# A change to a kernel

A Trainium2 kernel in raw Bass. Each change is traced through the code before it is run; then its result is given, and at the end why.

## The inputs

From the reference program:

~~~python
kernel_name = 'mk_decoder_preln_d2_seqx_r4_ca5b38'
~~~

The reference program's inputs, by name, type and shape:

~~~text
x: float32 [8, 112, 512]
ctx_2048: float32 [8, 375, 512]
mask_Bx1xSxS_fk0: float32 [8, 1, 112, 112]
mask_BxS2_bk0: bool [8, 375]
L0_attn_Wq: float32 [512, 32, 64]
L0_attn_bq: float32 [32, 64]
L0_attn_Wk: float32 [512, 8, 64]
L0_attn_bk: float32 [8, 64]
L0_attn_Wv: float32 [512, 8, 64]
L0_attn_bv: float32 [8, 64]
L0_attn_Wo: float32 [32, 64, 512]
L0_attn_bo: float32 [512]
L0_attn_sinks: float32 [32]
L0_xattn_Wq: float32 [512, 512]
L0_xattn_Wk: float32 [512, 512]
L0_xattn_Wv: float32 [512, 512]
L0_xattn_Wo: float32 [512, 512]
L0_xattn_gate: float32 [1, 32, 1, 1]
L0_ffn_router_logits: float32 [512, 8]
L0_ffn_gating_einsum: float32 [8, 2, 512, 512]
L0_ffn_linear: float32 [8, 512, 512]
L0_ffn_per_expert_scale: float32 [8]
L0_ffn_router_scale: float32 [512]
L1_attn_Wq: float32 [2048, 512]
L1_attn_Wk_down: float32 [64, 512]
L1_attn_Wk_up: float32 [512, 64]
L1_attn_Wv_down: float32 [96, 512]
L1_attn_Wv_up: float32 [512, 96]
L1_attn_k_anchor: float32 [512]
L1_attn_v_anchor: float32 [512]
L1_attn_Wo: float32 [512, 2048]
L1_ffn_amp_w: float32 [512, 512]
L1_ffn_amp_b: float32 [512]
L1_ffn_ph_w: float32 [512, 512]
L1_ffn_ph_b: float32 [512]
L1_ffn_ent_w: float32 [2, 512, 2048]
L1_ffn_ent_b: float32 [2, 2048]
L1_ffn_ent_pw: float32 [2, 2048, 512]
L1_ffn_ent_pb: float32 [2, 512]
L1_ffn_path_w: float32 [2, 2, 512, 512]
L1_ffn_path_b: float32 [2, 2, 512]
L1_ffn_phase: float32 [2, 2, 512]
L1_ffn_ln3_g: float32 [2, 512]
L1_ffn_ln3_b: float32 [2, 512]
L1_ffn_ln4_g: float32 [2, 512]
L1_ffn_ln4_b: float32 [2, 512]
~~~

## The kernel

This version passes the check below. Parts that the changes do not touch are left out, as marked.

~~~python
from contextlib import ExitStack
import numpy as np
import concourse.bass as bass
from concourse import mybir
F32 = mybir.dt.float32
U8 = mybir.dt.uint8
U32 = mybir.dt.uint32
ALU = mybir.AluOpType
ACT = mybir.ActivationFunctionType
AX = mybir.AxisListType
NBATCH = 8
S = 112
D = 512
SC = 375
KC = 125
UB = 2
NU = NBATCH // UB
# ... lines 18 to 31 left out
    def up(self, name, key, by=1):
        self.n[name] = self.n.get(name, 0) + by
        assert (name, key) not in self.value, (name, key)
        self.value[name, key] = self.n[name]
        return self.of(name), by
    def landed(self, name, key):
        return self.up(name, key, 16)
    def at(self, name, key):
        return (self.of(name), 0) if self.counting else (self.of(name), self.counted[name, key])
# ... lines 41 to 45 left out
    def wait_ge(self, sem, value):
        if value > self.seen.get(sem.name, 0):
            self.seen[sem.name] = value
            self.e.wait_ge(sem, value)
class Counted:
    def then_inc(self, *a):
        return self
    def wait_ge(self, *a, **k):
        return self
    indirect_dma_start = matmul = transpose = activation = tensor_tensor = tensor_scalar = scalar_tensor_tensor = wait_ge
    tensor_reduce = tensor_copy = bn_stats = bn_aggr = reciprocal = memset = dma_start = wait_ge
def spread(main, fill, cost):
    out, spent, k = [], 0.0, 0
    every = sum(cost(s) for s in main) / max(1e-9, sum(cost(s) for s in fill)) if fill else 0.0
    due = 0.0
    for s in main:
        out.append(s)
        spent += cost(s)
        while k < len(fill) and due + cost(fill[k]) * every / 2 <= spent:
            out.append(fill[k])
            due += cost(fill[k]) * every
            k += 1
    return out + fill[k:]
CST = {}
def constants():
    parts = []
    def add(name, a):
        at = sum(p.shape[1] for p in parts)
# ... lines 74 to 78 left out
    rot = np.zeros((128, 128), f)
# ... lines 80 to 88 left out
    c0, s0 = np.cos(ang), np.sin(ang)
# ... lines 90 to 105 left out
    spread = np.zeros((128, 512), f)
# ... lines 107 to 122 left out
NCOL = 92
ROWS = {"bv": (0, 512), "bo": (512, 512), "sinks": (1024, 32), "gate": (1056, 32), "pes": (1088, 8),
        "vanch": (1096, 512)}
NROW = 1608
# ... lines 127 to 133 stand in the diff
        "r5": 2.6, "t5": 0.4, "v5": 2.6, "ent": 1.75, "eb": 0.9}
def cost(step):
    return COST.get(step[0], 0.0)
def rows(st, bs):
    return [("stats", st, b) for b in bs] + [("scale", st, b) for b in bs] + [("turn", st, b) for b in bs]
def expert_rows(bs):
    out = [("scale", 2, bs[0])]
    for b in bs[1:]:
        out += [("scale", 2, b), ("turn", 2, b - 1)]
# ... lines 143 to 157 stand in the diff
    for c in range(4):
        for which in range(2):
            out.append(("pj", u, c, which))
            if behind:
                out.append(("rt", *behind))
            behind = (u, c, which)
    return out + [("rt", *behind)]
# ... lines 165 to 193 left out
        for k, step in ((1, ("xd", b)), (3, ("xr", b)), (4, ("xb", b)), (5, ("xw", b))):
# ... lines 195 to 199 left out
def cross():
    out, gaps = [], attendx()
    for b in range(NBATCH):
        fill = context(b + 1) + [("load", "ct", b + 2)] * (b + 2 < NBATCH) + [("vx", b + 1)] if b + 1 < NBATCH else [("load", "we", 0)]
        if b % UB == 0 and b // UB + 1 < NU:
            nxt = rows(1, (b + 2, b + 3)) + projectx(b // UB + 1)
            fill, nxt = fill + nxt[:len(nxt) // 2], nxt[len(nxt) // 2:]
        elif b // UB + 1 < NU:
            fill = fill + nxt
# ... lines 209 to 278 left out
def build_order():
    out = [("load", "x", 0), ("load", "cst", 0), ("load", "w0kv", 0), ("load", "x", 1)]
    out += [("load", "w0q", n) for n in range(4)] + [("load", "w0o", 0), ("load", "x", 2), ("load", "x", 3), ("load", "fill", 0)]
# ... lines 282 to 290 stand in the diff
    out += [("mix", 0), ("get", 4), ("mix", 1), ("get", 5)] + rows(3, (0, 1)) + [("mix", 2), ("get", 6), ("mix", 3), ("get", 7)] + project1(0)[:6]
    out += spread(project1(0)[6:], [("mix", b) for b in range(4, NBATCH)], lambda s: 1.0)
    for u in range(NU):
        fill = rows(3, (2 * u + 2, 2 * u + 3)) + project1(u + 1) if u + 1 < NU else []
        out += spread(attend1(u), fill, cost)
# ... lines 296 to 327 left out
def psum_use(step, late):
    k, a = step[0], step[1:]
    if k == "turn":
        at = {0: ALL if a[1] < 2 else ANY, 1: ANY if a[1] < 2 else LOW, 2: LOW, 3: ALL if a[1] < 2 else ANY, 4: (5, 6, 7),
              5: (4 + a[1] % 2,)}[a[0]]
        return at, 1, [("xT", a)]
    if k in ("kq0", "kq1", "ku"):
        return ALL if k == "kq0" and a[0] == 0 else ANY, 1, [("rope_in", (k, *a))]
# ... lines 336 to 348 stand in the diff
    if k == "td":
        return ANY, 1, [("td", a)]
    anyx = LOW if late else ANY
    if k == "pj":
        return anyx, 1, [("pj", a)]
# ... lines 354 to 403 left out
    bank, past = {}, {}
    taken, frees = [-1] * 8, [None] * 8
    late = False
    for n, step in enumerate(order):
# ... lines 408 to 413 left out
        bank[step] = got
# ... lines 415 to 419 left out
RSIZE = 18784
LQS, LOS = [1, 2, 6, 8], [0, 3, 4, 9]
GROUPS = [(0, 1, 2), (3, 4, 9), (6, 7, 8)]
def program(nc, a, out):
    with ExitStack() as ctx:
        def sb(name, shape, dt=F32):
            return ctx.enter_context(nc.sbuf_tensor(name, shape, dt))
        sems = Sems(lambda name: ctx.enter_context(nc.semaphore(name)))
        up, at, landed = sems.up, sems.at, sems.landed
        order = build_order()
        bank_of, past_of = place(order)
        PS = ctx.enter_context(nc.psum_tensor("PS", [128, 8, 512], F32))
        x = sb("x", [128, NBATCH, D])
        xT = sb("xT", [128, 4, NBATCH * S])
        W = sb("W", [128, WSLOTS, 2048])
        R = sb("R", [128, RSIZE])
        cst = sb("cst", [128, NCST])
        col = sb("col", [128, NCOL])
        row = sb("row", [128, NROW])
        st = sb("st", [128, NBATCH, 6])
        mv = sb("mv", [128, NBATCH, 2])
        rstd = sb("rstd", [128, NBATCH])
        veps = sb("veps", [128, NBATCH])
# ... lines 443 to 449 stand in the diff
        sums = sb("sums", [128, 2, 64])
        rT = sb("rT", [32, 2, S])
        ss8 = sb("ss8", [128, 8])
        wr2 = sb("wr2", [128, 4, 8])
        ls = sb("ls", [128, 3, 3, 8])
# ... lines 455 to 461 left out
        def RW(name, hi=S):
            at_, n = ROWS[name]
            return row[0:hi, at_:at_ + n]
        ident = C("ident")
        place_ = [0]
        def carve(n):
            o = place_[0]
            place_[0] += n
            assert place_[0] <= RSIZE, place_[0]
            return R[:, o:o + n]
        def by4(t):
            return t.rearrange("p (c n) -> p c n", c=4)
# ... lines 474 to 479 left out
        Wv = W[:, 5, :].rearrange("p (k n) -> p k n", k=4)
        Wo = W[:, 6:10, :].rearrange("p a (t n) -> p (a t) n", n=D)
        Q, K, V = [], [], []
# ... lines 483 to 496 stand in the diff
        QM, KX, VX, KcT = [], [], [], []
        QM.append(carve(8 * UT).rearrange("p (c a n) -> p c a n", c=4, a=2))
        KX.append(by4(carve(4 * UT)))
# ... lines 500 to 532 left out
        rt = R[:, RSIZE - 8 * D - 24 * 64:RSIZE - 8 * D].rearrange("p (z n) -> p z n", z=24)
# ... lines 534 to 585 left out
        def bcol(c):
            return slice(c * S, (c + 1) * S)
        slot_of, slot_past, last_of = {}, {}, [None, None]
        for n, step in enumerate([s for s in order if s[0] == "scale" and s[1] != 2]):
# ... lines 590 to 617 left out
        pt_slot = {s: n % 3 for n, s in enumerate(pts)}
# ... lines 619 to 625 left out
        def out_of(step, which):
            return at(("even_out", "odd_out")[which % 2], step)
        def tensor(e, w):
            def bank(step):
                for ev in past_of[step]:
                    w.wait_ge(*at(*ev))
                return bank_of[step][0]
            def turn(st_, b):
# ... lines 634 to 640 left out
            def turnh(n, l, part, b):
# ... lines 642 to 646 left out
            def rows_of(st_, u):
                for i in range(UB):
                    w.wait_ge(*at("xT", (st_, u * UB + i)))
                return slice(u * UT, (u + 1) * UT)
            def kq0(u, c):
# ... lines 652 to 659 left out
                o.then_inc(*up("proj", ("kq0", u, c)))
            def vp0(u, i):
# ... lines 662 to 666 left out
                o.then_inc(*up("proj", ("vp0", u, i)))
            def s0(u, n):
                bank(("s0", u, n))
                i, g, z = n // 2, n % 2, u % 2
                for j in range(4):
                    w.wait_ge(*at("rope", ("kq0", u, g)))
                    w.wait_ge(*at("rope", ("kq0", u, 2 + 4 * g + j)))
                    for ab in range(2):
                        for r in range(4):
                            ro = slice(32 * r, 32 * r + 32)
                            o = e.matmul(PS[0:S, r, bcol(j)], Q[z][ro, 4 * g + j, ab, bcol(i)], K[z][ro, g, ab, bcol(i)],
                                         start=ab == 0, stop=ab == 1)
# ... lines 679 to 714 stand in the diff
                tok = rows_of(1, u)
                w.wait_ge(*at(f"d_q{which}", "wx"))
                for k in range(4):
                    o = e.matmul(PS[:, m, 0:UT], Wx[which][:, k, c * 128:(c + 1) * 128], xT[:, k, tok], start=k == 0,
                                 stop=k == 3)
                o.then_inc(*up("proj", ("pj", u, c, which)))
            def rot(u, c, which):
                m = bank(("rt", u, c, which))
                w.wait_ge(*at("pj", (u, c, which)))
                e.matmul(PS[:, m, 0:UT], C("rot"), RT[:, rt_slot[u, c, which], 0, :], start=True, stop=True).then_inc(
                    *up("proj", ("rt", u, c, which)))
            def vx(b):
# ... lines 727 to 731 left out
                o.then_inc(*up("proj", ("vx", b)))
            def ck(b, c):
# ... lines 734 to 739 left out
                o.then_inc(*up("context", ("ck", b, c)))
            def cv(b, t):
# ... lines 742 to 747 left out
                o.then_inc(*up("context", ("cv", b, t)))
            def xs(b, c):
                bank(("xs", b, c))
                z, i = (b // UB) % 2, b % UB
                w.wait_ge(*at("qm", (b // UB, c)))
# ... lines 753 to 822 left out
            def route():
# ... lines 824 to 904 left out
            def p1(u, n, r):
# ... lines 906 to 911 left out
            def v1(u, n, r):
# ... lines 913 to 921 left out
            def o1(u, n, h):
# ... lines 923 to 943 left out
            def t5(b):
# ... lines 945 to 948 left out
                t.then_inc(*up("p_turned", ("t5", b)))
            def v5(b):
# ... lines 951 to 954 left out
                o.then_inc(*up("values", ("v5", b)))
# ... lines 956 to 976 left out
            def prod(n, l, part, b):
                m = bank(("prod", n, l, part, b))
                w.wait_ge(*at("xT", ("h", n)))
                if part == 0:
                    w.wait_ge(*out_of(("wc", l, 2), 2))
                    w.wait_ge(*out_of(("wc", l, 3), 3))
                else:
                    w.wait_ge(*at("paths", l))
                wk = W[:, 8 + l if part == 0 else 1 + l, :].rearrange("p (k n) -> p k n", k=4)
# ... lines 986 to 992 stand in the diff
                  "eb": eb, "amp": amp, "prod": prod}
            for step in order:
                if step[0] in do:
                    do[step[0]](*step[1:])
        def vector(e, w):
            steps_done = [0]
            def own():
                steps_done[0] += 1
                return up("v_own", steps_done[0])
            def settled():
                w.wait_ge(*at("v_own", steps_done[0]))
            def stats(st_, b):
# ... lines 1005 to 1010 left out
            def scale(st_, b):
                if st_ == 2:
                    w.wait_ge(*at("values", ("xv", 6, 3, 1)))
# ... lines 1014 to 1016 left out
                e.tensor_scalar(normed(st_, b), x[0:S, b, :], mv[0:S, b, 0:1], rstd[0:S, b:b + 1],
                                ALU.subtract, ALU.mult).then_inc(*up("xn", (st_, b)))
            def rope_in(k, u, c):
# ... lines 1020 to 1027 left out
                e.scalar_tensor_tensor(two(T4[:, 1, :]), B, bb, over(C(sin), UB), ALU.add, ALU.mult).then_inc(
                    *up("rope_half", (k, u, c)))
                e.scalar_tensor_tensor(two(T4[:, 2, :]), B, bb, over(C(cos), UB), ALU.add, ALU.mult)
                e.scalar_tensor_tensor(two(T4[:, 3, :]), A, ba, over(C(sin), UB), ALU.add, ALU.mult).then_inc(
# ... lines 1032 to 1075 stand in the diff
                e.tensor_tensor(x[0:S, b, :], x[0:S, b, :], PS[0:S, bank_of[step][0], :], ALU.add).then_inc(*up("x", step))
            def w0(u, n):
                b = u * UB + n // 2
                add(("w0", u, n), b, at("x", ("w0", u, n - 1)) if n % 2 else at("bo", b))
            def rot(u, c, which):
                r, m = rt_slot[u, c, which], bank_of["rt", u, c, which][0]
                w.wait_ge(*at("proj", ("rt", u, c, which)))
# ... lines 1083 to 1086 left out
            def ck(b, c):
                if c % 2:
                    w.wait_ge(*at("context", ("ck", b, c)))
                    e.tensor_copy(KcT[b % 2][:, c, :], PS[:, bank_of["ck", b, c][0], 0:SC]).then_inc(
                        *up("odd_out", ("ck", b, c)))
            def cv(b, t):
                if t % 2:
                    w.wait_ge(*at("context", ("cv", b, t)))
                    w.wait_ge(*at("zeros", f"c{b % 2}"))
                    e.tensor_copy(pairs(Vc[b % 2][0:KC, t, :]), by_pair(PS[0:KC, bank_of["cv", b, t][0], :])).then_inc(
                        *up("odd_out", ("cv", b, t)))
            def xm(b, c, piece):
                v3 = SX[0:S, c % 2, :].rearrange("p (h n) -> p h n", h=8)
                sm = sx[0:S, c % 2]
                if piece == 0:
                    w.wait_ge(*at("scores", ("xs", b, c)))
                    w.wait_ge(*at("d_mask", 0))
                    e.tensor_tensor(SX[0:S, c % 2, :].rearrange("p (r a n) -> p r a n", r=4, a=2),
                                    PS[0:S, 0:4, 0:2 * S].rearrange("p r (a n) -> p r a n", a=2),
                                    MK[0:S, b, :].unsqueeze(1).unsqueeze(1).to_broadcast([S, 4, 2, S]), ALU.add).then_inc(
                        *up("masked", (b, c)))
                elif piece == 1:
                    w.wait_ge(*at("masked", (b, c)))
                    e.tensor_reduce(sm[:, 0, :], v3, AX.X, ALU.max).then_inc(*up("own_max", (b, c)))
                elif piece == 3:
                    w.wait_ge(*at("sexp", (b, c)))
                    e.tensor_reduce(sums[0:S, b % 2, 8 * c:8 * c + 8], v3, AX.X, ALU.add).then_inc(*up("own_sum", (b, c)))
# ... lines 1114 to 1130 left out
                    e.tensor_copy(px_of[s][0:S, :], PS[0:S, bank_of[s][0], 0:448]).then_inc(*up("odd_out", s))
# ... lines 1132 to 1135 left out
                    e.tensor_copy(px_of[s][0:KC, :], PS[0:KC, bank_of[s][0], 0:448]).then_inc(*up("odd_out", s))
            def xd(b):
# ... lines 1138 to 1140 left out
                sm = sums[0:S, b % 2, :]
# ... lines 1142 to 1156 left out
            def route():
# ... lines 1158 to 1225 left out
                e.tensor_tensor(r8(17), ranks, experts8(base[0:S]), ALU.add).then_inc(*up("slots", 0))
# ... lines 1227 to 1298 left out
            def s1(u, n):
                m, zz = bank_of["s1", u, n][0], n % 2
                sm = ls[0:S, n % 3]
# ... lines 1302 to 1311 left out
            def p1(u, n, r):
                sm = ls[0:S, n % 3]
# ... lines 1314 to 1318 left out
                    e.tensor_copy(LP[0:S, lp_slot["p1", u, n, r], :], PS[0:S, bank_of["p1", u, n, r][0], 0:448]).then_inc(
                        *up("odd_out", ("p1", u, n, r)))
            def v1(u, n, r):
                sm = ls[0:S, n % 3]
# ... lines 1323 to 1328 left out
            def o1(u, n, h):
                if h:
                    w.wait_ge(*at("o_turned", ("o1", u, n, h)))
                    e.tensor_copy(LOT[:, 4 * h:4 * h + 4, :], by4(PS[:, bank_of["o1", u, n, h][0], 0:448])).then_inc(
                        *up("odd_out", ("o1", u, n, h)))
# ... lines 1334 to 1386 left out
            def wc(l):
                w.wait_ge(*at("product", (l, 15)))
                for m in (1, 3):
                    e.tensor_copy(W[:, 8 + l, m * 512:(m + 1) * 512], PS[:, m, :]).then_inc(*up("odd_out", ("wc", l, m)))
# ... lines 1391 to 1397 left out
            def wave(b):
                s_, c_ = wave_room(b)
                wave_end(H[0:S, b, :], s_, c_, ("w", b)).then_inc(*up("cos_sin", b))
            def paths(l):
                p0_, p1_ = (W[:, n + l, :].rearrange("p (k n) -> p k n", k=4) for n in (1, 5))
                m0, m1 = (rb(f"ph{l}{n}", 128).unsqueeze(1).to_broadcast([128, 4, D]) for n in range(2))
                w.wait_ge(*at("mode", 3))
                w.wait_ge(*at(f"d_path{l + 1}", 0))
                e.tensor_tensor(p0_, p0_, m0, ALU.mult).then_inc(*own())
                e.tensor_tensor(p1_, p1_, m1, ALU.mult).then_inc(*own())
                settled()
                e.tensor_tensor(p0_, p0_, p1_, ALU.add).then_inc(*up("paths", l))
# ... lines 1410 to 1420 left out
            def fin(n, l, part, b):
                y = TS[0:S, n % 4, :]
                w.wait_ge(*at("rstd", ("h", n)))
                e.tensor_scalar(y, y, mv[0:S, b, 0:1], rstd[0:S, b:b + 1], ALU.subtract, ALU.mult).then_inc(*own())
                settled()
                w.wait_ge(*at("d_rows2b", 0))
                e.tensor_tensor(y, y, rb(f"g{3 + part}{l}"), ALU.mult).then_inc(*up("gained", n))
# ... lines 1428 to 1439 stand in the diff
                elif step[0] in do:
                    do[step[0]](*step[1:])
        def scalar(e, w):
            def turn(st_, b):
                w.wait_ge(*at("turned", (st_, b)))
                e.activation(xT[:, :, bcol(b)], by4(PS[:, bank_of["turn", st_, b][0], 0:4 * S]), ACT.Copy).then_inc(
                    *up("xT", (st_, b)))
                if st_ == 2:
                    if b:
                        w.wait_ge(*at("sq", (2, b - 1)))
                    e.activation(xn[0:S, 0, :], XN2[0:S, b, :], ACT.Square, accum_out=ss8[0:S, b:b + 1]).then_inc(
                        *up("sq", (2, b)))
            def turnh(n, l, part, b):
# ... lines 1453 to 1474 stand in the diff
                if (u, c, which) in rt_past:
                    w.wait_ge(*at("ropex", rt_past[u, c, which]))
                e.activation(RT[:, rt_slot[u, c, which], 0, :], PS[:, bank_of["pj", u, c, which][0], 0:UT], ACT.Copy).then_inc(
                    *up("pj", (u, c, which)))
            def vx(b):
                w.wait_ge(*at("proj", ("vx", b)))
                w.wait_ge(*at("zeros", f"x{b % 2}"))
                e.activation(pairs(VX[b % 2][0:S, :]), by_pair(PS[0:S, bank_of["vx", b][0], :]), ACT.Copy).then_inc(
                    *up("vx", (b,)))
            def ck(b, c):
                if c % 2 == 0:
                    w.wait_ge(*at("context", ("ck", b, c)))
                    e.activation(KcT[b % 2][:, c, :], PS[:, bank_of["ck", b, c][0], 0:SC], ACT.Copy).then_inc(
                        *up("even_out", ("ck", b, c)))
            def cv(b, t):
                if t % 2 == 0:
                    w.wait_ge(*at("context", ("cv", b, t)))
                    w.wait_ge(*at("zeros", f"c{b % 2}"))
                    e.activation(pairs(Vc[b % 2][0:KC, t, :]), by_pair(PS[0:KC, bank_of["cv", b, t][0], :]),
                                 ACT.Copy).then_inc(*up("even_out", ("cv", b, t)))
            def xm(b, c, piece):
                if piece == 2:
                    w.wait_ge(*at("shifted", (b, c)))
                    e.activation(SX[0:S, c % 2, :], SX[0:S, c % 2, :], ACT.Exp).then_inc(*up("sexp", (b, c)))
            def cm(b, c, par, first):
# ... lines 1500 to 1502 left out
                for r in (first, first + 1):
                    n = 32 + 8 * c + 2 * r + par
                    e.activation(p_of(b, c, par)[0:S, r, :], PS[0:S, r, 0:SC], ACT.Exp, bias=nmx[0:S, par, r:r + 1],
                                 accum_out=sums[0:S, b % 2, n:n + 1]).then_inc(*up("cexp", (b, c, par, r)))
            def xt(b, c, par):
                s = ("xt", b, c, par)
                if not turned_by(s):
                    w.wait_ge(*at("p_turned", s))
                    e.activation(px_of[s][0:S, :], PS[0:S, bank_of[s][0], 0:448], ACT.Copy).then_inc(*up("even_out", s))
# ... lines 1512 to 1529 left out
            def route():
# ... lines 1531 to 1546 left out
            def s1(u, n):
                sm = ls[0:S, n % 3]
                v3 = LS[0:S, n % 2, :].rearrange("p (h n) -> p h n", h=8)
                w.wait_ge(*at("shift1", (u, n)))
                for h in range(8):
                    o = e.activation(v3[:, h, :], v3[:, h, :], ACT.Exp, bias=sm[:, 1, h:h + 1], scale=scale1,
                                     accum_out=sm[:, 2, h:h + 1])
                o.then_inc(*up("exp", ("s1", u, n)))
            def p1(u, n, r):
                if r == 0:
                    w.wait_ge(*at("x", ("mix", NBATCH - 1)))
                    w.wait_ge(*at("p_turned", ("p1", u, n, r)))
                    e.activation(LP[0:S, lp_slot["p1", u, n, r], :], PS[0:S, bank_of["p1", u, n, r][0], 0:448],
                                 ACT.Copy).then_inc(*up("even_out", ("p1", u, n, r)))
            def o1(u, n, h):
                if h == 0:
                    w.wait_ge(*at("o_turned", ("o1", u, n, h)))
                    e.activation(LOT[:, 0:4, :], by4(PS[:, bank_of["o1", u, n, h][0], 0:448]), ACT.Copy).then_inc(
                        *up("even_out", ("o1", u, n, h)))
            def r5(b):
                w.wait_ge(*at("shift5", b))
                e.activation(S5[0:S, b % 2, :], S5[0:S, b % 2, :], ACT.Exp, bias=s5[0:S, b, 1:2], scale=scale5,
                             accum_out=s5[0:S, b, 2:3]).then_inc(*up("exp5", b))
            def t5(b):
                w.wait_ge(*at("p_turned", ("t5", b)))
                e.activation(P5[0:KC, b % 2, :, :].rearrange("p t n -> p (t n)"), PS[0:KC, bank_of["t5", b][0], 0:3 * S],
                             ACT.Copy).then_inc(*up("p5", (b,)))
            def wc(l):
                w.wait_ge(*at("product", (l, 15)))
                for m in (0, 2):
                    e.activation(W[:, 8 + l, m * 512:(m + 1) * 512], PS[:, m, :], ACT.Copy).then_inc(
                        *up("even_out", ("wc", l, m)))
                e.activation(BC[0:S, l, :], PS[0:S, 4, :], ACT.Copy).then_inc(*up("bc", (l,)))
            def sines(v, s_, c_, scale, event):
# ... lines 1581 to 1583 left out
                e.activation(c_, c_, ACT.Sin, bias=C("halfpi", 0, v.shape[0]), scale=-scale / 2).then_inc(*up("sines", event))
# ... lines 1585 to 1592 left out
            def wave(b):
                s_, c_ = wave_room(b)
                w.wait_ge(*at("tanh", b))
                if b >= 2:
                    w.wait_ge(*at("cos_sin", b - 2))
# ... lines 1598 to 1604 stand in the diff
            for step in order:
                if step[0] in do:
                    do[step[0]](*step[1:])
        def gpsimd(e, w):
            def power(key, b):
                w.wait_ge(*at("veps", key))
                w.wait_ge(*at("mhalf", 0))
                e.tensor_tensor(rstd[0:S, b:b + 1], veps[0:S, b:b + 1], mhalf[0:S, 0:1], ALU.pow).then_inc(*up("rstd", key))
            def scale(st_, b):
                if st_ == 0:
# ... lines 1615 to 1620 stand in the diff
                e.tensor_tensor(dst[:, 0, :], T4[:, 0, :], T4[:, 1, :], ALU.subtract)
                w.wait_ge(*at("rope_in", (k, u, c)))
                e.tensor_tensor(dst[:, 1, :], T4[:, 2, :], T4[:, 3, :], ALU.add).then_inc(*up("rope", (k, u, c)))
            def rot(u, c, which):
                r = rt_slot[u, c, which]
                w.wait_ge(*at("pj", (u, c, which)))
# ... lines 1627 to 1636 left out
                e.tensor_tensor(QM[u % 2][:, c, :, :], RT[:, r, 1, :].unsqueeze(1).to_broadcast([128, 2, UT]),
                                C("parity").unsqueeze(2).to_broadcast([128, 2, UT]), ALU.mult).then_inc(*up("qm", (u, c)))
            def zeros_first():
                w.wait_ge(*at("attended", ("w0", NU - 2, 3)))
                w.wait_ge(*at("rope", ("kq0", NU - 1, 9)))
                e.memset(VX[0], 0.0).then_inc(*up("zeros", "x0"))
            def zeros():
                w.wait_ge(*at("x", ("w0", NU - 1, 3)))
                for z in range(2):
                    e.memset(X1[:, 3072 * z:3072 * z + 3072], 0.0).then_inc(*up("zeros", f"c{z}"))
                e.memset(VX[1], 0.0).then_inc(*up("zeros", "x1"))
            def route():
                w.wait_ge(*at("var", 0))
                for n in range(8):
                    e.memset(rsl(rt, 9)[:, :, n:n + 1], 8.0 - n).then_inc(*up("rank", n))
                e.tensor_tensor(rt[0:S, 8, 8:16], rt[0:S, 8, 0:8], mhalf[0:S, 0:8], ALU.pow).then_inc(*up("rms", 0))
            def put(b):
# ... lines 1654 to 1659 left out
            def get(b):
# ... lines 1661 to 1668 left out
            def bcomb(l):
# ... lines 1670 to 1672 left out
            def wave(b):
# ... lines 1674 to 1676 left out
            def paths(l):
# ... lines 1678 to 1683 left out
            def turnh(n, l, part, b):
# ... lines 1685 to 1690 left out
                e.tensor_tensor(TS[0:S, n % 4, :], H[0:S, b, :], rb(f"entpb{l}" if part == 0 else f"pb{l}0"), ALU.add).then_inc(
                    *up("biased", n))
            def fin(n, l, part, b):
                w.wait_ge(*at("gained", n))
# ... lines 1695 to 1704 stand in the diff
                    power(step[1:], step[2])
                elif step[0] in ("kq0", "ku", "kq1"):
                    rope(*step)
                elif step[0] == "prod":
                    power(("h", step[1]), step[4])
                elif step == ("load", "ct", 0):
                    zeros_first()
                elif step == ("load", "mask", 0):
                    zeros()
                elif step[0] in do:
                    do[step[0]](*step[1:])
        def sync(e, w):
            def put(name, key, *pairs):
# ... lines 1718 to 1726 left out
            def load(what, *k):
# ... lines 1728 to 1738 left out
                elif what == "wx":
                    w.wait_ge(*at("proj", ("kq0", NU - 1, 9)))
                    put(f"d_q{n}", "wx", (W[:, n:n + 1, :], a["wx"][:, n:n + 1, :]))
                elif what == "ct":
                    w.wait_ge(*at("context", ("cv", n - 1, 2)) if n else at("proj", ("kq0", NU - 1, 9)))
                    put("d_ct", n, (CT, a["ctxT"][n]))
                elif what == "mask":
                    w.wait_ge(*at("x", ("w0", NU - 1, 3)))
# ... lines 1747 to 1812 left out
                elif what == "out":
                    for i in range(UB):
                        w.wait_ge(*at("x", ("fin", n * UB + i)))
# ... lines 1816 to 1819 left out
            w.wait_ge(*at("d_out", NU - 1))
# ... lines 1821 to 1839 left out
def kmaj(w):
    k, n = w.shape
    return w.reshape(k // 128, 128, n).transpose(1, 0, 2)
def slots(w):
    return np.ascontiguousarray(w.reshape(128, -1, 2048))
def layout(i):
    o = {"consts": CONSTS}
    o["x"] = i["x"].transpose(1, 0, 2)
    q = kmaj(i["L0_attn_Wq"].reshape(512, 2048)).reshape(128, 4, 2, 4, 4, 32, 2)
    q = q.transpose(0, 2, 4, 1, 6, 3, 5)
    o["w0q"] = slots(q)
# ... lines 1851 to 1857 stand in the diff
    g = i["L0_ffn_gating_einsum"].transpose(0, 3, 1, 2).reshape(8, 4, 128, 1024).transpose(0, 2, 1, 3)
    ln = i["L0_ffn_linear"].reshape(8, 4, 128, 512).transpose(0, 2, 1, 3)
    o["we"] = np.concatenate([g.reshape(8, 128, 4096), ln.reshape(8, 128, 2048)], 2).reshape(8, 128, 3, 2048)
    q = kmaj(i["L1_attn_Wq"].T).reshape(128, 4, 2, 2, 4, 2, 64).transpose(0, 2, 4, 1, 5, 3, 6)
# ... lines 1862 to 1864 left out
    small = np.zeros((128, 1664), np.float32)
# ... lines 1866 to 1890 left out
    rows = [i["L0_attn_bv"].ravel(), i["L0_attn_bo"], i["L0_attn_sinks"], i["L0_xattn_gate"].ravel(),
# ... lines 1892 to 1905 left out
~~~

## The check

Each version is built for the chip and then run in the instruction-level simulator with its race detector on. The run must end, and the outputs must be finite and agree with the reference within bounds. A version can fail by a data race, a semaphore race, a deadlock, NaN or inf, wrong values, a read of memory that it has not written, or a refusal by the build. The simulator fills memory that was never written with NaN and refuses most reads of bytes that still belong to an earlier tile. The race detector takes semaphore waits and drains, with what follows from them, as order. Queue order serves between TensorE's matmuls and transposes, except in the row-tile case below; on another engine it does not order a compute instruction's write after an earlier compute instruction's read, whatever the distance. It also counts as data races, when nothing orders them, two engines on one PSUM bank and 32-partition quadrant, reads included; two matmuls from different row tiles of one tiling mode into one bank and quadrant; and two Pool instructions in which different Q7 cores both read or both write the same 16 partitions, the cores being counted from each operand's start partition. A wait on an engine's compute instruction covers its earlier compute instructions. Most reads of SBUF or PSUM bytes last written under another tensor's name are refused, padding included.

## Change 1, to the kernel above

~~~diff
--- before.py
+++ after.py
@@ -127,7 +127,7 @@
 ROW2 = ["ampb", "phb", "ph00", "ph01", "ph10", "ph11", "entpb0", "entpb1", "pb00", "pb01", "pb10", "pb11",
         "g30", "b30", "g31", "b31", "g40", "b40", "g41", "b41"]
 WSLOTS = 10
-COST = {"turn": 0.45, "kq0": 1.6, "vp0": 1.75, "s0": 1.3, "p0": 0.42, "v0": 0.85, "o0": 0.42, "w0": 6.9,
+COST = {"turn": 0.45, "kq0": 1.6, "vp0": 1.75, "s0": 1.3, "p0": 0.42, "v0": 0.8, "w0": 6.9,
         "pj": 1.55, "rt": 0.4, "vx": 1.75, "ck": 2.55, "cv": 3.5, "xs": 0.45, "xc": 0.65, "xt": 0.42, "xct": 0.45,
         "xv": 0.25, "xcv": 0.25, "xr": 0.2, "xb": 1.8, "xw": 3.5,
         "td": 1.5, "ku": 0.8, "vp1": 0.9, "s1": 2.6, "p1": 0.42, "v1": 1.0, "o1": 0.42, "w1": 6.9,
@@ -143,15 +143,26 @@
     return out + [("turn", 2, bs[-1])]
 def project0(u):
     return [("kq0", u, c) for c in range(2)] + [("vp0", u, i) for i in range(UB)] + [("kq0", u, c) for c in range(2, 10)]
-def attend0(u):
+def attend0(n):
+    at = [(m // 4, m % 4) if 0 <= m < 4 * NU else None for m in (n, n - 1, n - 2)]
+    here, behind, last = at
     out = []
-    for n in range(5):
-        if n < 4:
-            out.append(("s0", u, n))
-        if n:
-            m = n - 1
-            out += [("p0", u, m, 0), ("p0", u, m, 1), ("p0", u, m, 2), ("v0", u, m, 0), ("p0", u, m, 3), ("v0", u, m, 1),
-                    ("v0", u, m, 2), ("v0", u, m, 3), ("o0", u, m, 0), ("o0", u, m, 1), ("w0", u, m)]
+    if here:
+        out += [("s0", *here), ("m0", *here, 0)]
+    if behind:
+        out += [("p0", *behind, 0), ("p0", *behind, 1)]
+    if here:
+        out += [("m0", *here, 1)]
+    if behind:
+        out += [("p0", *behind, 2), ("v0", *behind, 0), ("p0", *behind, 3)]
+    if here:
+        out += [("d0", *here, 0)]
+    if last:
+        out += [("w0", *last)]
+    if behind:
+        out += [("v0", *behind, 1)]
+    if here:
+        out += [("d0", *here, 1)]
     return out
 def projectx(u):
     out, behind = [], None
@@ -282,9 +293,11 @@
     out += rows(0, (0, 1)) + rows(0, (2, 3)) + project0(0)
     for u in range(NU - 1):
         fill = rows(0, (2 * u + 4, 2 * u + 5)) if u + 2 < NU else []
-        out += spread(attend0(u), fill + project0(u + 1), cost)
+        out += spread([s for n in range(4) for s in attend0(4 * u + n)], fill + project0(u + 1), cost)
     out += [("load", "wx", n) for n in range(4)] + [("load", "ct", 0)]
-    out += spread(attend0(NU - 1), rows(1, (0, 1)) + projectx(0) + [("vx", 0)] + [("ck", 0, c) for c in range(4)], cost)
+    out += attend0(4 * NU - 4)
+    out += spread([s for n in range(4 * NU - 3, 4 * NU + 2) for s in attend0(n)],
+                  rows(1, (0, 1)) + projectx(0) + [("vx", 0)] + [("ck", 0, c) for c in range(4)], cost)
     out += [("load", "mask", 0)] + [("cv", 0, t) for t in range(3)] + [("load", "ct", 1)]
     out += cross() + [("scale", 2, 6), ("turn", 2, 6)]
     out += experts()
@@ -336,13 +349,13 @@
     if k in ("vp0", "vp1"):
         return ALL if k == "vp0" and a[0] == 0 else ANY, 1, [("vproj", (k, *a))]
     if k == "s0":
-        return (0, 1, 2, 3), 4, [("sub", a)] * 4
+        return (0, 1, 2, 3), 4, [("exp", ("m0", *a, h)) for h in (0, 0, 1, 1)]
     if k == "s1":
         z = 2 * (a[1] % 2)
         return (z, z + 1), 2, [("causal", a)] * 2
-    if k in ("p0", "o0", "p1", "o1"):
+    if k in ("p0", "v0", "p1", "o1"):
         return ANY, 1, [(("even_out", "odd_out")[a[2] % 2], step)]
-    if k in ("v0", "v1"):
+    if k == "v1":
         return ANY, 1, [("on", step)]
     if k in ("w0", "w1"):
         return ANY, 1, [("x", step)]
@@ -443,7 +456,7 @@
         mhalf = sb("mhalf", [128, 16])
         xn = sb("xn", [128, 2, D])
         small = sb("small", [128, 2, 5, 32])
-        rec4 = sb("rec4", [128, 16])
+        nsink = sb("nsink", [128, 32])
         tg = sb("tg", [128, 32])
         sx = sb("sx", [128, 2, 2, 8])
         nmx = sb("nmx", [128, 2, 4])
@@ -483,14 +496,13 @@
         for z in range(2):
             Q.append(carve(16 * UT).rearrange("p (c a n) -> p c a n", c=8, a=2))
             K.append(carve(4 * UT).rearrange("p (c a n) -> p c a n", c=2, a=2))
-            V.append(carve(UB * 520).rearrange("p (b h n) -> p b h n", b=UB, h=8))
+            V.append(carve(UB * 512).rearrange("p (b h n) -> p b h n", b=UB, h=8))
             if z == 0:
                 T4a = carve(4 * UT).rearrange("p (k n) -> p k n", k=4)
                 half0 = place_[0]
         SS = carve(2 * 1792).rearrange("p (z n) -> p z n", z=2)
         PT = carve(3 * 448).rearrange("p (z n) -> p z n", z=3)
-        O = carve(1024)
-        OT = carve(8 * S).rearrange("p (t n) -> p t n", t=8)
+        OT = carve(2 * 8 * S).rearrange("p (z t n) -> p z t n", z=2, t=8)
         place_[0] = 0
         X0 = W[:, 4:6, :].rearrange("p a n -> p (a n)")
         X1 = W[:, 6:10, :].rearrange("p a n -> p (a n)")
@@ -679,36 +691,27 @@
                 o.then_inc(*up("scores", ("s0", u, n)))
             def p0(u, n, q):
                 m = bank(("p0", u, n, q))
-                w.wait_ge(*at("exp", ("s0", u, n)))
+                w.wait_ge(*at("scaled", (u, n, q)))
                 for h in range(4):
                     f = (q * 4 + h) * S
                     t = e.transpose(PS[0:S, m, bcol(h)], SS[0:S, n % 2, f:f + S], ident[0:S, 0:S])
                 t.then_inc(*up("p_turned", ("p0", u, n, q)))
-            def v0(u, n, q):
-                m = bank(("v0", u, n, q))
+            def v0(u, n, a):
+                m = bank(("v0", u, n, a))
                 i, g, z = n // 2, n % 2, u % 2
-                w.wait_ge(*out_of(("p0", u, n, q), q))
                 w.wait_ge(*at("vproj", ("vp0", u, i)))
-                w.wait_ge(*at("ones", "v0"))
-                slot = pt_slot["p0", u, n, q]
-                for h in range(4):
-                    o = e.matmul(PS[0:S, m, h * 65:h * 65 + 65], PT[0:S, slot, bcol(h)], V[z][0:S, i, 4 * g + q, :],
-                                 start=True, stop=True)
-                o.then_inc(*up("values", ("v0", u, n, q)))
-            def o0(u, n, h):
-                m = bank(("o0", u, n, h))
-                w.wait_ge(*at("on", ("v0", u, n, 2 * h + 1)))
-                for c in range(4):
-                    f = (4 * h + c) * 128
-                    t = e.transpose(PS[:, m, bcol(c)], O[0:S, f:f + 128], ident[0:S, 0:S])
-                t.then_inc(*up("o_turned", ("o0", u, n, h)))
+                for q in (2 * a, 2 * a + 1):
+                    w.wait_ge(*out_of(("p0", u, n, q), q))
+                    o = e.matmul(PS[64 * (q % 2):64 * (q % 2) + 64, m, 0:448], V[z][0:S, i, 4 * g + q, :],
+                                 PT[0:S, pt_slot["p0", u, n, q], :], start=True, stop=True)
+                o.then_inc(*up("values", ("v0", u, n, a)))
             def w0(u, n):
                 m, g = bank(("w0", u, n)), n % 2
                 w.wait_ge(*at("d_w0o", 0))
-                for h in range(2):
-                    w.wait_ge(*out_of(("o0", u, n, h), h))
+                for a in range(2):
+                    w.wait_ge(*out_of(("v0", u, n, a), a))
                 for c in range(8):
-                    o = e.matmul(PS[0:S, m, :], OT[:, c, :], Wo[:, g * 8 + c, :], start=c == 0, stop=c == 7)
+                    o = e.matmul(PS[0:S, m, :], OT[:, n % 2, c, :], Wo[:, g * 8 + c, :], start=c == 0, stop=c == 7)
                 o.then_inc(*up("attended", ("w0", u, n)))
             def pj(u, c, which):
                 m = bank(("pj", u, c, which))
@@ -986,7 +989,7 @@
                 for k in range(4):
                     o = e.matmul(PS[0:S, m, :], xT[:, k, bcol(b)], wk[:, k, :], start=k == 0, stop=k == 3)
                 o.then_inc(*up("mixed", n))
-            do = {"turn": turn, "turnh": turnh, "kq0": kq0, "vp0": vp0, "s0": s0, "p0": p0, "v0": v0, "o0": o0, "w0": w0,
+            do = {"turn": turn, "turnh": turnh, "kq0": kq0, "vp0": vp0, "s0": s0, "p0": p0, "v0": v0, "w0": w0,
                   "pj": pj, "rt": rot, "vx": vx, "ck": ck, "cv": cv, "xs": xs, "xc": xc, "xt": xt, "xct": xct, "xv": xv,
                   "xcv": xcv, "xr": xr, "xb": xb, "xw": xw, "route": route, "rank": rank, "bt": bt, "gu": gu, "dn": dn, "td": td, "ku": ku, "vp1": vp1,
                   "kq1": kq1, "s1": s1, "p1": p1, "v1": v1, "o1": o1, "w1": w1, "r5": r5, "t5": t5, "v5": v5, "ent": ent,
@@ -1032,44 +1035,35 @@
                     *up("rope_in", (k, u, c)))
             def vp0(u, i):
                 w.wait_ge(*at("proj", ("vp0", u, i)))
-                e.tensor_tensor(V[u % 2][0:S, i, :, 0:64], PS[0:S, bank_of["vp0", u, i][0], :].rearrange("p (h n) -> p h n", h=8),
+                e.tensor_tensor(V[u % 2][0:S, i, :, :], PS[0:S, bank_of["vp0", u, i][0], :].rearrange("p (h n) -> p h n", h=8),
                                 RW("bv").rearrange("p (h n) -> p h n", h=8), ALU.add).then_inc(*up("vproj", ("vp0", u, i)))
-            def s0(u, n):
-                g, z = n % 2, n % 2
-                sm = small[0:S, z]
-                pss = PS[0:S, 0:4, 0:448].rearrange("p r (j n) -> p r j n", j=4)
-                sk = RW("sinks")[:, 16 * g:16 * g + 16]
+            def m0(u, n, h):
+                g, sm, hs = n % 2, small[0:S, n % 2], slice(8 * h, 8 * h + 8)
                 w.wait_ge(*at("scores", ("s0", u, n)))
-                e.tensor_reduce(sm[:, 0, 0:16], pss, AX.X, ALU.max).then_inc(*own())
-                settled()
-                e.tensor_tensor(sm[:, 1, 0:16], sm[:, 0, 0:16], sk, ALU.max).then_inc(*own())
-                settled()
-                e.tensor_tensor(SS[0:S, z, :].rearrange("p (r j n) -> p r j n", r=4, j=4), pss,
-                                sm[:, 1, 0:16].rearrange("p (r j) -> p r j", r=4).unsqueeze(3).to_broadcast([S, 4, 4, S]),
-                                ALU.subtract).then_inc(*up("sub", (u, n)))
-                e.tensor_tensor(sm[:, 2, 0:16], sk, sm[:, 1, 0:16], ALU.subtract).then_inc(*up("sink", (u, n)))
+                e.tensor_reduce(sm[:, 0, hs], PS[0:S, 2 * h:2 * h + 2, 0:448].rearrange("p r (j n) -> p r j n", j=4), AX.X,
+                                ALU.max, negate=True).then_inc(*own())
+                settled()
+                e.tensor_tensor(sm[:, 1, hs], sm[:, 0, hs], nsink[0:S, 16 * g + 8 * h:16 * g + 8 * h + 8], ALU.min).then_inc(
+                    *up("shift", (u, n, h)))
+                w.wait_ge(*at("shift", (u, n, h)))
+                e.tensor_tensor(sm[:, 2, hs], sm[:, 1, hs], RW("sinks")[:, 16 * g + 8 * h:16 * g + 8 * h + 8],
+                                ALU.add).then_inc(*up("sink", (u, n, h)))
+            def d0(u, n, h):
+                sm, hs = small[0:S, n % 2], slice(8 * h, 8 * h + 8)
+                w.wait_ge(*at("exp", ("m0", u, n, h)))
+                e.tensor_tensor(sm[:, 4, hs], sm[:, 4, hs], sm[:, 3, hs], ALU.add).then_inc(*own())
+                settled()
+                e.reciprocal(sm[:, 4, hs], sm[:, 4, hs]).then_inc(*up("recip0", (u, n, h)))
             def p0(u, n, q):
                 if q % 2:
                     w.wait_ge(*at("p_turned", ("p0", u, n, q)))
                     e.tensor_copy(PT[0:S, pt_slot["p0", u, n, q], :], PS[0:S, bank_of["p0", u, n, q][0], 0:448]).then_inc(
                         *up("odd_out", ("p0", u, n, q)))
-            def v0(u, n, q):
-                sm = small[0:S, n % 2]
-                pv = PS[0:S, bank_of["v0", u, n, q][0], 0:260].rearrange("p (h n) -> p h n", h=4)
-                rec = rec4[0:S, 4 * q:4 * q + 4]
-                w.wait_ge(*at("values", ("v0", u, n, q)))
-                w.wait_ge(*at("sink_exp", (u, n)))
-                e.tensor_tensor(rec, pv[:, :, 64], sm[:, 3, 4 * q:4 * q + 4], ALU.add).then_inc(*own())
-                settled()
-                e.reciprocal(rec, rec).then_inc(*own())
-                settled()
-                e.tensor_tensor(O[0:S, q * 256:(q + 1) * 256].rearrange("p (h n) -> p h n", h=4), pv[:, :, 0:64],
-                                rec.unsqueeze(2).to_broadcast([S, 4, 64]), ALU.mult).then_inc(*up("on", ("v0", u, n, q)))
-            def o0(u, n, h):
-                if h % 2:
-                    w.wait_ge(*at("o_turned", ("o0", u, n, h)))
-                    e.tensor_copy(OT[:, 4 * h:4 * h + 4, :], by4(PS[:, bank_of["o0", u, n, h][0], 0:448])).then_inc(
-                        *up("odd_out", ("o0", u, n, h)))
+            def v0(u, n, a):
+                if a:
+                    w.wait_ge(*at("values", ("v0", u, n, a)))
+                    e.tensor_copy(OT[:, n % 2, 4:8, :], by4(PS[:, bank_of["v0", u, n, a][0], 0:448])).then_inc(
+                        *up("odd_out", ("v0", u, n, a)))
             def add(step, b, before):
                 w.wait_ge(*at("attended", step))
                 w.wait_ge(*before)
@@ -1428,12 +1422,14 @@
                 if (l, part) == (1, 1):
                     w.wait_ge(*at("h", n))
                     e.tensor_tensor(x[0:S, b, :], x[0:S, b, :], H[0:S, b, :], ALU.add).then_inc(*up("x", ("fin", b)))
-            do = {"stats": stats, "scale": scale, "vp0": vp0, "s0": s0, "p0": p0, "v0": v0, "o0": o0, "w0": w0, "rt": rot,
+            do = {"stats": stats, "scale": scale, "vp0": vp0, "m0": m0, "d0": d0, "p0": p0, "v0": v0, "w0": w0, "rt": rot,
                   "ck": ck, "cv": cv, "xm": xm, "cm": cm, "xt": xt, "xct": xct, "xd": xd, "xb": xb, "xw": xw,
                   "route": route, "rank": rank, "bt": bt, "gu": gu, "mix": mix, "vp1": vp1, "s1": s1, "p1": p1, "v1": v1, "o1": o1, "w1": w1,
                   "mu": mask5, "mode": mode, "r5": r5, "t5": t5, "v5": v5, "wc": wc, "amp": amp, "wave": wave,
                   "paths": paths, "prod": prod, "fin": fin}
             wr()
+            e.tensor_scalar(nsink[:, :], row[:, ROWS["sinks"][0]:ROWS["sinks"][0] + 32], -1.0, None, ALU.mult).then_inc(*own())
+            settled()
             for step in order:
                 if step[0] in ("kq0", "ku", "kq1"):
                     rope_in(*step)
@@ -1453,22 +1449,28 @@
                 w.wait_ge(*at("turned", ("h", n)))
                 e.activation(xT[:, :, bcol(b)], by4(PS[:, bank_of["turnh", n, l, part, b][0], 0:4 * S]), ACT.Copy).then_inc(
                     *up("xT", ("h", n)))
-            def s0(u, n):
-                z = n % 2
-                w.wait_ge(*at("sub", (u, n)))
-                e.activation(SS[0:S, z, :], SS[0:S, z, :], ACT.Exp).then_inc(*up("exp", ("s0", u, n)))
-                w.wait_ge(*at("sink", (u, n)))
-                e.activation(small[0:S, z, 3, 0:16], small[0:S, z, 2, 0:16], ACT.Exp).then_inc(*up("sink_exp", (u, n)))
+            def m0(u, n, h):
+                z, sm = n % 2, small[0:S, n % 2]
+                w.wait_ge(*at("shift", (u, n, h)))
+                if n >= 2 or u:
+                    w.wait_ge(*at("p_turned", ("p0", *((u, n - 2) if n >= 2 else (u - 1, n + 2)), 3)))
+                for r in (2 * h, 2 * h + 1):
+                    for j in range(4):
+                        k = 4 * r + j
+                        e.activation(SS[0:S, z, k * S:k * S + S], PS[0:S, r, bcol(j)], ACT.Exp, bias=sm[:, 1, k:k + 1],
+                                     accum_out=sm[:, 4, k:k + 1])
+                w.wait_ge(*at("sink", (u, n, h)))
+                e.activation(sm[:, 3, 8 * h:8 * h + 8], sm[:, 2, 8 * h:8 * h + 8], ACT.Exp).then_inc(*up("exp", ("m0", u, n, h)))
             def p0(u, n, q):
                 if q % 2 == 0:
                     w.wait_ge(*at("p_turned", ("p0", u, n, q)))
                     e.activation(PT[0:S, pt_slot["p0", u, n, q], :], PS[0:S, bank_of["p0", u, n, q][0], 0:448],
                                  ACT.Copy).then_inc(*up("even_out", ("p0", u, n, q)))
-            def o0(u, n, h):
-                if h == 0:
-                    w.wait_ge(*at("o_turned", ("o0", u, n, h)))
-                    e.activation(OT[:, 0:4, :], by4(PS[:, bank_of["o0", u, n, h][0], 0:448]), ACT.Copy).then_inc(
-                        *up("even_out", ("o0", u, n, h)))
+            def v0(u, n, a):
+                if a == 0:
+                    w.wait_ge(*at("values", ("v0", u, n, a)))
+                    e.activation(OT[:, n % 2, 0:4, :], by4(PS[:, bank_of["v0", u, n, a][0], 0:448]), ACT.Copy).then_inc(
+                        *up("even_out", ("v0", u, n, a)))
             def pj(u, c, which):
                 w.wait_ge(*at("proj", ("pj", u, c, which)))
                 w.wait_ge(*at("rope", ("kq0", NU - 1, 9)))
@@ -1598,7 +1600,7 @@
                 if b == 4:
                     w.wait_ge(*at("amped", (7, 1)))
                 sines(H[0:S, b, :], s_, c_, float(np.pi), ("w", b))
-            do = {"turn": turn, "turnh": turnh, "s0": s0, "p0": p0, "o0": o0, "pj": pj, "vx": vx, "ck": ck, "cv": cv, "xm": xm,
+            do = {"turn": turn, "turnh": turnh, "m0": m0, "p0": p0, "v0": v0, "pj": pj, "vx": vx, "ck": ck, "cv": cv, "xm": xm,
                   "cm": cm, "xt": xt, "xct": xct, "xu": xu, "xr": xr, "route": route, "gu": gu, "dn": dn, "td": td, "s1": s1, "p1": p1,
                   "o1": o1, "r5": r5, "t5": t5, "wc": wc, "mode": mode, "bound": bound, "wave": wave}
             gate()
@@ -1615,6 +1617,13 @@
                     w.wait_ge(*at("xn", (0, b)))
                     w.wait_ge(*at("d_cst", 0))
                     e.tensor_tensor(x[0:S, b, :], x[0:S, b, :], RW("bo"), ALU.add).then_inc(*up("bo", b))
+            def d0(u, n, h):
+                z, sm = n % 2, small[0:S, n % 2]
+                w.wait_ge(*at("recip0", (u, n, h)))
+                for q in (2 * h, 2 * h + 1):
+                    v = SS[0:S, z, 448 * q:448 * q + 448].rearrange("p (h n) -> p h n", h=4)
+                    e.tensor_tensor(v, v, sm[:, 4, 4 * q:4 * q + 4].unsqueeze(2).to_broadcast([S, 4, S]), ALU.mult).then_inc(
+                        *up("scaled", (u, n, q)))
             def rope(k, u, c):
                 dst, _, _, _, T4 = rope_of((k, u, c))
                 w.wait_ge(*at("rope_half", (k, u, c)))
@@ -1695,10 +1704,7 @@
                 w.wait_ge(*at("xT", ("h", n)))
                 e.tensor_tensor(H[0:S, b, :], TS[0:S, n % 4, :], rb(f"b{3 + part}{l}"), ALU.add).then_inc(*up("h", n))
             e.memset(mhalf[:, :], -0.5).then_inc(*up("mhalf", 0))
-            for z in range(2):
-                o = e.memset(V[z][0:S, :, :, 64:65], 1.0)
-            o.then_inc(*up("ones", "v0"))
-            do = {"scale": scale, "rt": rot, "route": route, "put": put, "get": get, "bcomb": bcomb, "wave": wave, "paths": paths,
+            do = {"scale": scale, "d0": d0, "rt": rot, "route": route, "put": put, "get": get, "bcomb": bcomb, "wave": wave, "paths": paths,
                   "turnh": turnh, "fin": fin}
             for step in order:
                 if step[0] == "stats":
@@ -1851,7 +1857,7 @@
     k = kmaj(i["L0_attn_Wk"].reshape(512, 512)).reshape(128, 4, 2, 4, 32, 2).transpose(0, 1, 2, 5, 3, 4)
     v = kmaj(i["L0_attn_Wv"].reshape(512, 512))
     o["w0kv"] = np.ascontiguousarray(np.stack([k.reshape(128, 2048), v.reshape(128, 2048)], 1))
-    o["w0o"] = slots(kmaj(i["L0_attn_Wo"].reshape(2048, 512)))
+    o["w0o"] = slots(kmaj(i["L0_attn_Wo"].reshape(2, 2, 2, 4, 64, 512).transpose(0, 1, 3, 2, 4, 5).reshape(2048, 512)))
     o["wx"] = np.stack([kmaj(i["L0_xattn_" + w]).reshape(128, 2048) for w in ("Wq", "Wk", "Wv", "Wo")], 1)
     o["mask"] = i["mask_Bx1xSxS_fk0"][:, 0].transpose(1, 0, 2)
     o["ctxT"] = i["ctx_2048"].transpose(0, 2, 1).reshape(8, 4, 128, SC).transpose(0, 2, 1, 3)
~~~

### Trace

1. The hunks, in order.
   - COST: `v0` 0.8, `o0` dropped. This moves the fill placement of `spread`.
   - `attend0(n)` is now a flat three-stage pipeline over tiles m = 4u+n: `here`, `behind`, `last`. New steps are `m0` and `d0`.
   - `build_order`: flat loops; `attend0(4*NU-4)` alone after `("load","ct",0)`; then a spread over tiles 13 to 17.
   - `psum_use`: s0 banks 0,1 are freed by exp half 0 and banks 2,3 by half 1; v0 is freed by even_out/odd_out.
   - Buffers: `rec4` becomes `nsink` [128,32]; V loses its ones column; `O` goes; `OT` has two slots.
   - PE: p0 waits `scaled`; v0 writes transposed values at partitions 0 and 64 of one bank; o0 goes.
   - Vector: m0, d0, v0, and the setup of `nsink`.
   - Scalar: m0 with per-head Exp and accum_out, and v0.
   - Pool: d0 scales SS; the ones memset goes.
   - Layout: rows of w0o are permuted.

2. Softmax algebra. `negate=True` gives -max; `ALU.min` with -sink gives shift = -max(max, sink). Exp with `bias=sm[:,1,k]` gives exp(score + shift), and `sm[:,2]` = sink + shift. The denominator is `sm[:,4]+sm[:,3]`, then its reciprocal. The values hold. `nsink` reads all 128 partitions of `row`; the wait inside `wr()` and the load of `row` are left out, so nothing is concluded there.

3. Score banks. Could Vector and Scalar read one bank and quadrant at once? Vector half 0 reads banks 0,1 and raises `shift`; Scalar half 0 waits `shift (u,n,0)` and reads the same banks. Vector half 1 meanwhile reads banks 2,3. The next s0 overwrites after `("exp",("m0",*a,h))`, raised after the bank reads. This closes.

4. Reuse of `small` and SS at tile m+2. Scalar m0 waits `p_turned` of (u,n-2,3), or (u-1,n+2,3); that transpose followed `scaled (…,3)`, hence both Pool multiplies and Vector's reciprocal. Vector overwrites rows 1 and 2 of `small` after d0 of tile m-2 waited `exp`. Closed by `w.wait_ge(*at("exp", ("m0", u, n, h)))`.

5. The v0 matmuls. lhsT is [112,64], rhs is [112,448], and output goes to partitions 0-63 or 64-127, 1792 bytes of one bank. Both operands start at partition 0, so there is one row tile and two column tiles. The Trainium skill's PSUM page clears has_written bits only in the quadrants written, so the second start leaves the first result alone. Legal.

6. Wo order. OT chunk 4a+j holds, on partition 64(q%2)+d, kv head q = 2a+q%2 and query j. The layout reshape (g,a,qq,j,d) transposed to (g,a,j,qq,d) makes row chunk 8g+4a+j with rows (qq,d). It matches `Wo[:, g * 8 + c, :]`.

7. PT and OT slots. PT index 3 reuses slot 0 after v0(…,0) in PE order; the next tile's index 5 reuses slot 2 after v0(…,1). OT slot n%2 is rewritten after `values` of v0(m), and w0(m-2) was issued in attend0(m), before attend0(m+1) issues v0(m). TensorE matmuls complete in program order, so this closes.

8. V overwritten too soon by the fill? For u=2 the fill costs 19.5 and the main list 45.92, so `every` is about 2.355. `vp0(3,0)` enters at spent 10.68, before v0(1,3,1), but it writes V[1] row i=0 while v0(1,3,·) reads i=1. `vp0(3,1)` needs 13.72, reached in attend0(9), after v0(1,3,1). No overlap.

9. Pool now does work inside the pipeline. Does any unchanged Pool wait fall across the new order? `elif step == ("load", "ct", 0): zeros_first()` runs at that step's place in Pool's queue, and its first line is `w.wait_ge(*at("attended", ("w0", NU - 2, 3)))`. With NU = 4 that is w0(2,3), tile m = 11.

10. Where is w0(2,3) issued? `last` is tile n-2, so it sits in attend0(13). The loop over u = 0,1,2 ends with attend0(11), whose `last` is tile 9. Then come the wx loads, `("load","ct",0)`, attend0(12) with last = (2,2), and the spread that begins with attend0(13). So Pool waits for a matmul two pipeline trips ahead.

11. Does PE reach w0(2,3) without Pool? Before it in attend0(13), PE has s0(3,1), p0(3,0,0), p0(3,0,1), p0(3,0,2), v0(3,0,0) and p0(3,0,3). The transpose p0(3,0,0) begins with `w.wait_ge(*at("scaled", (u, n, q)))`, that is scaled (3,0,0).

12. Who raises scaled (3,0,0)? Only Pool's d0(3,0,0), by `*up("scaled", (u, n, q))`. Step d0(3,0,0) stands in attend0(12), after `("load","ct",0)` in the order. Each engine walks `for step in order:`, so Pool's wait for w0(2,3) stands before its d0(3,0,0).

13. The cycle is: Pool waits attended w0(2,3); PE must first pass p0(3,0,0), which waits scaled (3,0,0); that needs Pool's d0(3,0,0), queued behind the wait. Could the attended count be met by another w0? The semaphore counts increments in PE issue order; w0(2,3) supplies the value, and the earlier w0 steps stop at (2,2). The later w1-type steps come later still on PE. Nothing opens the cycle.

14. Before the change w0(NU-2,3) ended its unit's attend0 list, ahead of the load, and Pool raised nothing that attention tiles needed, so the same wait was harmless. The second wait of `zeros_first`, rope kq0(3,9), concerns fill from the u=2 loop, ahead of the load, and passes.

15. The other Pool block, `zeros()` at `("load","mask",0)`, waits x of w0(3,3). That step is in attend0(17), before the mask load, and all d0 steps precede it. It closes.

16. Weighing: arithmetic, PSUM, slot reuse and column tiles hold where printed. The cycle in steps 9 to 13 holds on every schedule, and no output is stored before it. Forecast: the run gets into the last self-attention unit and stops with Pool, PE and then the others waiting for ever.

Verdict before the run: it deadlocks (chance of passing: 3 in 100).

### Result

The version deadlocked.

~~~text
DeadlockException: Deadlock detected!
simulate(): machine quiescent with 24 timeline(s) still parked — deadlock:
  core 0 I-10144: parked on SemWait { wait: SyncWait { sync_type: semaphore, id: 208, ant_name: Some("rstd"), wait_mode: sem_ge_imm, wait_value: Some(9), wait_reg: None }, receive_overhead_ns: 7 }
  core 0 I-13641: parked on SemWait { wait: SyncWait { sync_type: semaphore, id: 154, ant_name: Some("turned"), wait_mode: sem_ge_imm, wait_value: Some(9), wait_reg: None }, receive_overhead_ns: 8 }
  core 0 I-15626: parked on SemWait { wait: SyncWait { sync_type: semaphore, id: 119, ant_name: Some("attended"), wait_mode: sem_ge_imm, wait_value: Some(12), wait_reg: None }, receive_overhead_ns: 8 }
  core 0 I-1981: parked on SemWait { wait: SyncWait { sync_type: semaphore, id: 153, ant_name: Some("xn"), wait_mode: sem_ge_imm, wait_value: Some(9), wait_reg: None }, receive_overhead_ns: 29 }
[cut]
~~~

## Trying a fix

Steps 9 to 13 found it: `attended` at 12 is w0(2,3), awaited in `zeros_first`; `rstd`, `xn` and `turned` at 9 are stage 1's first row, starved behind it. The message is cut. Pool needs only unit 2's last buffer reader, v0(2,3,1), which precedes every d0(3,·) dependence.

~~~diff
--- before.py
+++ after.py
@@ -1647,5 +1647,5 @@
                                 C("parity").unsqueeze(2).to_broadcast([128, 2, UT]), ALU.mult).then_inc(*up("qm", (u, c)))
             def zeros_first():
-                w.wait_ge(*at("attended", ("w0", NU - 2, 3)))
+                w.wait_ge(*at("values", ("v0", NU - 2, 3, 1)))
                 w.wait_ge(*at("rope", ("kq0", NU - 1, 9)))
                 e.memset(VX[0], 0.0).then_inc(*up("zeros", "x0"))
~~~

v0(2,3,1) needs `scaled` of tile 11 only, whose d0 steps precede the load in Pool's queue, so the cycle opens. Waiting for it also covers PE's earlier reads of Q[0], K[0] and V[0]. The risk is the left-out placement of `VX[0]`: bytes protected by w0(2,3) alone would now race. Unit 3 already shared the other buffers, so that is unlikely. The left-out `wr()` before `nsink` is a smaller risk. Chance of passing: 82 in 100.

The patched version passed the check.

The pass confirms that the moved wait opens the cycle and cures the fault in the simulator; the patched version was not run on a chip. It adds no order and gives up no part of the change. "unit 2's last buffer reader" is false: `w0(2,3)` reads `OT` later; `v0(2,3,1)` is the last to read `V[0]`. That `VX[0]` spares `OT` was a guess at left-out lines, which the check bears out.

## Why change 1 failed

The rule comes from the code: each engine walks `order` in sequence, so a wait may name a later step only if that step needs nothing, directly or through other engines, from behind the wait. Formerly `w0(2,3)` closed its unit's list before `("load", "ct", 0)`, which kept the wait satisfiable. A chip would likely hang too (not run); the Trainium skill's hang page names unsatisfiable semaphore waits as a cause.

The trace in hindsight. The link named in steps 11 to 13, `scaled (3,0,0)`, is real in the code, but the run stopped earlier: stage 0 raises `xn` eight times, so the wait for `xn` at 9 is for row (1,0), and PE stood at `turn(1,0)`, whose own lines are left out. The cycle that the run met went through the fill: `xn` comes from Vector's `scale`, parked on `rstd`, which Pool's `power` raises at `stats(1,0)`, also behind `zeros_first`. Step 11's list, "PE has s0(3,1), p0(3,0,0)", leaves out the fill turns between those two.

Step 14 is false where it says "Pool raised nothing that attention tiles needed". Pool raised `rope`, which `s0` waits on, and `ones`, which the old `v0` waited on; these preceded the load in Pool's order.

Step 1's "tiles 13 to 17" is false: these are arguments of `attend0`, and the tiles end at 15.

Step 7 rested on a left-out list, `pts`. The pass of the patched version settles the doubts of steps 2 to 8 in the simulator.

To carry over. When a change delays a step in a software pipeline, look for every wait on that step placed by another marker in the order, and check what the waiting engine must still supply, fill steps included, before the delayed step can run.
